# A change to a kernel

A Trainium2 kernel in Tile. Each change is traced through the code before it is run; then its result is given, and at the end why.

## The inputs

From the reference program:

~~~python
kernel_name = 'mk_adj_preln_d2_adj_512_bb5bd6'
~~~

The reference program's inputs, by name, type and shape:

~~~text
x: float32 [64, 256, 512]
adj: float32 [64, 256, 256]
L0_gnn_Wq_w: float32 [512, 512]
L0_gnn_Wq_b: float32 [512]
L0_gnn_Wk_w: float32 [512, 512]
L0_gnn_Wk_b: float32 [512]
L0_gnn_Wv_w: float32 [512, 512]
L0_gnn_Wv_b: float32 [512]
L1_gnn_W: float32 [512, 512]
L1_gnn_b: float32 [512]
~~~

## The kernel

This version passes the check below.

~~~python
from contextlib import ExitStack
import concourse.bass as bass
import concourse.tile as tile
from concourse import mybir
from concourse.bass import ts
from concourse.masks import make_identity
from concourse._compat import with_exitstack
F32 = mybir.dt.float32
AF = mybir.ActivationFunctionType
ALU = mybir.AluOpType
AX = mybir.AxisListType
@with_exitstack
def kernel_body(
    ctx: ExitStack,
    tc: tile.TileContext,
    x: bass.AP,
    adj: bass.AP,
    wq: bass.AP,
    bq: bass.AP,
    wk: bass.AP,
    bk: bass.AP,
    wv: bass.AP,
    bv: bass.AP,
    w1: bass.AP,
    b1: bass.AP,
    out: bass.AP,
):
    nc = tc.nc
    P = 128
    B, N, D = x.shape
    G = 2
    NP = B // G
    NB = N // P
    Q = 32
    NQ = P // Q
    TB = G * NB
    NT = G * N
    DC = D // P
    HD = D // 2
    EPS = 1e-5
    A11, A12, A22, S1, S2, S3, S4 = range(7)
    const = ctx.enter_context(tc.tile_pool(name="const", bufs=1))
    xp = ctx.enter_context(tc.tile_pool(name="xp", bufs=2))
    hp = ctx.enter_context(tc.tile_pool(name="hp", bufs=3))
    ap = ctx.enter_context(tc.tile_pool(name="ap", bufs=2))
    p1 = ctx.enter_context(tc.tile_pool(name="p1", bufs=1))
    p2 = ctx.enter_context(tc.tile_pool(name="p2", bufs=2))
    sm = ctx.enter_context(tc.tile_pool(name="sm", bufs=4))
    dr = ctx.enter_context(tc.tile_pool(name="dr", bufs=2, space=bass.MemoryType.DRAM))
    ps_m = ctx.enter_context(tc.tile_pool(name="ps_m", bufs=6, space=bass.MemoryType.PSUM))
    ps_k = ctx.enter_context(tc.tile_pool(name="ps_k", bufs=1, space=bass.MemoryType.PSUM))
    x_tiles, a_tiles, q_tiles = {}, {}, {}
    sub, add, mult = ALU.subtract, ALU.add, ALU.mult
    def of_graph(tile_, g):
        return tile_.rearrange("p (nb g) k -> p g nb k", g=G)[:, g]
    def in_dram(t, p, g):
        return t[G * p + g].rearrange("(nb p) k -> p nb k", p=P)
    def load_x(p):
        x_tiles[p] = xp.tile([P, TB, D], F32, tag="x", name=f"x_{p}")
        for g in range(G):
            nc.sync.dma_start(of_graph(x_tiles[p], g), in_dram(x, p, g))
    feats = {}
    def load_features(p):
        feats[p] = hp.tile([P, TB, D], F32, tag="h", name=f"h_a{p}")
        for g in range(G):
            nc.sync.dma_start(of_graph(feats[p], g), in_dram(x, p, g))
    def load_a(p):
        a_tiles[p] = ap.tile([P, TB, N], F32, tag="a", name=f"a_{p}")
        for g in range(G):
            nc.sync.dma_start(of_graph(a_tiles[p], g), in_dram(adj, p, g))
    def load_blocks(p):
        q_tiles[p] = p1.tile([P, NB, G * N // Q, Q], F32, tag="aq", name=f"aq_{p}")
        blocks = adj[G * p : G * p + G].rearrange(
            "g (j c) (kt i r) -> i c kt (g j) r", c=Q, i=NQ, r=Q
        )
        for i in range(NQ):
            nc.sync.dma_start(q_tiles[p][i * Q : (i + 1) * Q], blocks[i])
    wk_rows = p1.tile([P, DC, D], F32, tag="gT", name="wk_rows")
    wq_w1 = p1.tile([P, 7, 2, HD], F32, tag="yS", name="wq_w1")
    wq_rows = wq_w1[:, 0:DC].rearrange("p c h d -> p c (h d)")
    w1_21 = wq_w1[:, DC]
    wv_rows = p2.tile([P, DC, D], F32, tag="hT", name="wv_rows")
    w1_set = const.tile([P, 7, 2, HD], F32, tag="w1", name="w1_set")
    b_qk = const.tile([P, 2, DC], F32, tag="b_qk", name="b_qk")
    bqT, bkT = b_qk[:, 0], b_qk[:, 1]
    b1_all = const.tile([P, D], F32, tag="b1", name="b1_all")
    nc.gpsimd.dma_start(bqT, bq.rearrange("(c p) -> p c", p=P))
    nc.gpsimd.dma_start(bkT, bk.rearrange("(c p) -> p c", p=P))
    for half in range(2):
        cols = slice(half * HD, (half + 1) * HD)
        nc.sync.dma_start(
            wk_rows[:, :, cols], wk[:, cols].rearrange("(c p) d -> p c d", p=P)
        )
        nc.scalar.dma_start(
            wq_rows[:, :, cols], wq[:, cols].rearrange("(c p) d -> p c d", p=P)
        )
    load_features(0)
    load_a(0)
    nc.sync.dma_start(wv_rows, wv.rearrange("(c p) d -> p c d", p=P))
    load_features(1)
    load_a(1)
    def load_the_rest():
        load_features(2)
        spread_degrees(0)
        load_blocks(0)
        load_x(0)
        load_x(1)
        w1_view = w1.rearrange("(j t p) (i f) -> i j p t f", p=P, t=2, f=HD)
        nc.sync.dma_start(w1_set[:, A11], w1_view[0, 0])
        nc.sync.dma_start(w1_set[:, A12], w1_view[0, 1])
        nc.sync.dma_start(w1_21, w1_view[1, 0])
        nc.sync.dma_start(w1_set[:, A22], w1_view[1, 1])
        nc.sync.dma_start(b1_all, b1.partition_broadcast(P))
    ident = const.tile([P, P], F32, tag="ident", name="ident")
    make_identity(nc, ident)
    ones_sq = const.tile([P, P], F32, tag="ones_sq", name="ones_sq")
    nc.gpsimd.memset(ones_sq, 1.0)
    minus_half = const.tile([P, TB], F32, tag="mhalf", name="minus_half")
    nc.gpsimd.memset(minus_half, -0.5)
    m_set = const.tile([P, 7, 2, HD], F32, tag="m", name="m_set")
    v_set = const.tile([P, 7, 2, HD], F32, tag="wv", name="v_set")
    gb = const.tile([P, DC], F32, tag="gb", name="gb")
    c_all = ps_k.tile([P, D], F32, tag="c", name="c_all")
    b1_row = ps_k.tile([P, D], F32, tag="b1_row", name="b1_row")
    s0 = const.tile([P, 1], F32, tag="s0", name="s0")
    def weight_sums(w, w21, eng=nc.vector):
        eng.tensor_tensor(w[:, S1], w21, w[:, A22], add)
        eng.tensor_tensor(w[:, S2], w[:, S1], w[:, A11], sub)
        eng.tensor_tensor(w[:, S3], w[:, A11], w21, sub)
        eng.tensor_tensor(w[:, S4], w[:, A12], w[:, S2], sub)
    def half_of(w, w21, i, j):
        return w21 if (i, j) == (1, 0) else w[:, (A11, A12, None, A22)[2 * i + j]]
    def run_in():
        pm = ps_m.tile([P, P], F32, tag="pm", name="pm_run_in")
        for _ in range(7):
            nc.tensor.matmul(pm, ones_sq, ones_sq, start=True, stop=True)
    def merge_query_key():
        m21 = p1.tile([P, 2, HD], F32, tag="A1", name="m21")
        for half, dcs in ((0, (0, 1)), (1, (0, 1)), (0, (2, 3)), (1, (2, 3))):
            for dc in dcs:
                pm = ps_m.tile([P, HD], F32, tag="pm", name=f"pm_mT_{dc}_{half}")
                for oc in range(DC):
                    nc.tensor.matmul(
                        pm,
                        wq_rows[:, oc, ts(dc, P)],
                        wk_rows[:, oc, ts(half, HD)],
                        start=oc == 0,
                        stop=oc == DC - 1,
                    )
                copy = nc.scalar.copy if dc < 2 else nc.vector.tensor_copy
                copy(half_of(m_set, m21, half, dc // 2)[:, dc % 2, :], pm)
        weight_sums(m_set, m21)
    def weighted_rows(w, b, tag):
        acc = p1.tile([P, D], F32, tag=tag, name=f"wr_{tag}")
        nc.vector.tensor_scalar(acc, w[:, 0, :], b[:, 0:1], None, mult)
        for oc in range(1, DC):
            last = nc.vector.scalar_tensor_tensor(
                acc, w[:, oc, :], b[:, oc : oc + 1], acc, mult, add
            )
        return acc, last.ins
    def bias_products():
        bb = const.tile([P, DC], F32, tag="bb", name="bb")
        nc.vector.tensor_tensor(bb, bqT, bkT, mult)
        bs = const.tile([P, 1], F32, tag="bs", name="bs")
        nc.vector.tensor_reduce(bs, bb, AX.X, add)
        g_rows, last = weighted_rows(wk_rows, bqT, "A0")
        return bs, g_rows, last
    def bias_terms(bs, g_rows):
        pc = ps_m.tile([P, DC + 1], F32, tag="pm", name="pc_gb")
        for dc in range(DC):
            nc.tensor.matmul(
                pc[:, dc : dc + 1], g_rows[:, ts(dc, P)], ones_sq[:, 0:1], start=True, stop=True
            )
        nc.tensor.matmul(pc[:, DC : DC + 1], ones_sq, bs, start=True, stop=True)
        nc.vector.tensor_copy(gb, pc[:, 0:DC])
        nc.vector.tensor_copy(s0, pc[:, DC : DC + 1])
    def query_row(c_rows):
        nc.tensor.matmul(c_all, ones_sq, c_rows, start=True, stop=True)
    def transpose_value_weight():
        v21 = p1.tile([P, 2, HD], F32, tag="U3", name="v21")
        for dc in range(DC):
            pt = ps_m.tile([P, DC, P], F32, tag="pm", name=f"pt_wv_{dc}")
            for oc in range(DC):
                nc.tensor.transpose(pt[:, oc, :], wv_rows[:, oc, ts(dc, P)], ident)
            flat = pt.rearrange("p c o -> p (c o)")
            for half in range(2):
                nc.scalar.copy(
                    half_of(v_set, v21, half, dc // 2)[:, dc % 2, :], flat[:, ts(half, HD)]
                )
        return v21
    norms, deg, ds, terms, blocks, hTs, parts, second, sides = ({} for _ in range(9))
    flats, gTs, query_parts, weights, row_sums, turned, wTs, weight_parts, value_parts, aTs = (
        {} for _ in range(10)
    )
    node_parts = {}
    measured, offsets = [], []
    def inverse_root(src, plus, name, tag="ir_r"):
        s = sm.tile([P, TB], F32, tag="ir_s", name=f"irs_{name}")
        nc.gpsimd.tensor_scalar(s, src, plus, None, add)
        r = sm.tile([P, TB], F32, tag=tag, name=f"irr_{name}")
        nc.gpsimd.tensor_tensor(r, s, minus_half, ALU.pow)
        return r
    def scale_offset(xt, name, order, scale=None):
        mv = sm.tile([P, TB, 2], F32, tag="mv", name=f"mv_{name}")
        for t in order:
            st = sm.tile([P, 6], F32, tag="st", name=f"st_{name}_{t}")
            nc.vector.bn_stats(st, xt[:, t, :])
            last = nc.vector.bn_aggr(mv[:, t, :], st)
        measured.append(last.ins)
        rd = inverse_root(mv[:, :, 1], EPS, name)
        if scale is not None:
            rs = sm.tile([P, TB], F32, tag="rs", name=f"rs_{name}")
            nc.gpsimd.tensor_tensor(rs, rd, scale, mult)
            rd = rs
        nm = sm.tile([P, TB], F32, tag="nm", name=f"nm_{name}")
        nc.gpsimd.tensor_scalar(nm, mv[:, :, 0], -1.0, None, mult)
        nb = sm.tile([P, TB], F32, tag="nb", name=f"nb_{name}")
        offsets.append(nc.gpsimd.tensor_tensor(nb, nm, rd, mult).ins)
        return rd, nb
    def normed(h, xt, rd, nb):
        for t in range(TB):
            nc.scalar.activation(
                h[:, t, :],
                xt[:, t, :],
                AF.Relu,
                bias=nb[:, t : t + 1],
                scale=rd[:, t : t + 1],
            )
    def measure(p):
        norms[p] = scale_offset(feats[p], f"a{p}", range(TB))
    def norm_features(p):
        normed(feats[p], feats[p], *norms[p])
    def measure_again(p):
        norms[p] = scale_offset(x_tiles[p], f"b{p}", (2, 3, 0, 1), deg[p][0])
    def claim(p):
        second[p] = hp.tile([P, TB, D], F32, tag="h", name=f"h_b{p}")
    def second_norm(p):
        normed(second[p], x_tiles[p], *norms[p])
    def degrees(p):
        sums = sm.tile([P, TB], F32, tag="deg", name=f"deg_{p}")
        nc.vector.tensor_reduce(sums, a_tiles[p], AX.X, add)
        d = inverse_root(sums, 1.0, f"d{p}", "d")
        flats[p] = dr.tile([NT], F32, tag="drow", name=f"dflat_{p}")
        nc.sync.dma_start(flats[p].rearrange("(t p) -> p t", p=P), d)
        deg[p] = d, None
    def spread_degrees(p):
        row = p1.tile([P, NT], F32, tag="drow", name=f"drow_{p}")
        nc.sync.dma_start(row, flats[p].partition_broadcast(P))
        deg[p] = deg[p][0], row
    def weigh_degrees(p):
        a, (d, row) = a_tiles[p], deg[p]
        s = sm.tile([P, TB], F32, tag="s", name=f"s_{p}")
        scratch = p1.tile([P, N], F32, tag="ad", name=f"ad_{p}")
        row_of = row.rearrange("p (nb g q) -> p g nb q", g=G, q=P)
        for t in range(TB):
            nc.vector.scalar_tensor_tensor(
                scratch.rearrange("p (nb q) -> p nb q", q=P),
                a[:, t, :].rearrange("p (nb q) -> p nb q", q=P),
                1.0,
                row_of[:, t % G],
                mult,
                mult,
                accum_out=s[:, t : t + 1],
            )
        nc.vector.tensor_tensor(s, s, d, add)
        ds[p] = sm.tile([P, TB], F32, tag="ds", name=f"ds_{p}")
        nc.vector.tensor_tensor(ds[p], s, d, mult)
    def add_graph_bias(p):
        xt = x_tiles[p]
        for t in range(TB):
            nc.vector.scalar_tensor_tensor(
                xt[:, t, :], b1_row, ds[p][:, t : t + 1], xt[:, t, :], mult, add
            )
    def find_terms(p):
        acc = sm.tile([P, TB], F32, tag="ka", name=f"ka_{p}")
        scratch = p1.tile([P, D], F32, tag="gS", name=f"hc_{p}")
        for t in range(TB):
            nc.vector.scalar_tensor_tensor(
                scratch, feats[p][:, t, :], 1.0, c_all, mult, mult, accum_out=acc[:, t : t + 1]
            )
        terms[p] = sm.tile([P, TB], F32, tag="ks", name=f"ks_{p}")
        nc.vector.tensor_scalar(terms[p], acc, s0[:, 0:1], None, add)
    def turn_blocks(p):
        blocks[p] = p1.tile([P, TB, D], F32, tag="hq", name=f"hq_{p}")
        for t in range(TB):
            nc.vector.transpose(blocks[p][:, t, :], feats[p][:, t, :])
    def transpose_features(p):
        hTs[p] = p2.tile([P, DC, NT], F32, tag="hT", name=f"hT_{p}")
        for t in range(TB):
            pt = ps_m.tile([P, DC, P], F32, tag="pm", name=f"pt_h_{p}_{t}")
            for dc in range(DC):
                nc.tensor.transpose(pt[:, dc, :], feats[p][:, t, ts(dc, P)], ident)
            nc.scalar.copy(hTs[p][:, :, ts(t, P)], pt)
    def move(p, first, last):
        if first == 0:
            hTs[p] = p2.tile([P, DC, NT], F32, tag="hT", name=f"hT_{p}")
        src = blocks[p].rearrange("p t (dc j c) -> p j dc t c", j=NQ, c=Q)
        dst = hTs[p].rearrange("p dc (t i c) -> p i dc t c", i=NQ, c=Q)
        for n in range(first, last):
            i, j = n // NQ, n % NQ
            nc.scalar.copy(dst[j * Q : (j + 1) * Q, i], src[i * Q : (i + 1) * Q, j])
    def left_sums(eng, parts_, s, steps=(0, 1)):
        a11, a12, a21, a22 = parts_
        s1, s2, s4 = (s[:, i] for i in range(3))
        if 0 in steps:
            eng.tensor_tensor(s1, a21, a22, add)
            last = eng.tensor_tensor(s2, s1, a11, sub)
        if 1 in steps:
            eng.tensor_tensor(a21, a11, a21, sub)
            last = eng.tensor_tensor(s4, a12, s2, sub)
        if eng is nc.gpsimd:
            read(last)
        return a11, a12, a22, s1, s2, a21, s4
    def right_sums(eng, parts_, t):
        b11, b12, b21, b22 = parts_
        t1, t2, t4 = (t[:, i] for i in range(3))
        eng.tensor_tensor(t1, b12, b11, sub)
        eng.tensor_tensor(t2, b22, t1, sub)
        eng.tensor_tensor(b12, b22, b12, sub)
        last = eng.tensor_tensor(t4, b21, t2, sub)
        if eng is nc.gpsimd:
            read(last)
        return b11, b21, b22, t1, t2, b12, t4
    def halves(tile_):
        return [tile_[:, 2 * i : 2 * i + 2, ts(n, N)] for i in range(2) for n in range(2)]
    def find_feature_sums(p):
        hS = p1.tile([P, 3, 2, N], F32, tag="hS", name=f"hS_{p}")
        parts[p] = right_sums(nc.vector if p < 2 else nc.gpsimd, halves(hTs[p]), hS)
    def find_query_sums(p):
        gS = p1.tile([P, 3, 2, N], F32, tag="gS", name=f"gS_{p}")
        a11, a21, a12, a22 = halves(gTs[p])
        query_parts[p] = left_sums(nc.vector, (a11, a12, a21, a22), gS)
    def scale_weights(p, eng=None):
        rs = sm.tile([P, TB], F32, tag="rsum", name=f"rsum_{p}")
        nc.vector.reciprocal(rs, row_sums[p])
        for t in range(TB):
            row = weights[p][:, t // G, t % G]
            if eng:
                eng.tensor_scalar(row, row, rs[:, t : t + 1], None, mult)
            else:
                nc.scalar.mul(row, row, rs[:, t : t + 1])
    def turn_weights(p):
        turned[p] = p1.tile([P, NB, G, NB, P], F32, tag="gS", name=f"eq_{p}")
        for qb in range(NB):
            nc.vector.transpose(
                turned[p][:, qb].rearrange("p g kb k -> p (g kb k)"),
                weights[p][:, qb].rearrange("p g kb k -> p (g kb k)"),
            )
    def move_weights(p, first, last, eng=None):
        if first == 0:
            wTs[p] = p1.tile([P, NB, G, NB, P], F32, tag="wT", name=f"wT_{p}")
        src = turned[p].rearrange("p qb g kb (j c) -> p j (qb g kb) c", c=Q)
        dst = wTs[p].rearrange("p qb g kb (i c) -> p i (qb g kb) c", c=Q)
        for n in range(first, last):
            i, j = n // NQ, n % NQ
            copy = eng.tensor_copy if eng else nc.scalar.copy
            copy(dst[j * Q : (j + 1) * Q, i], src[i * Q : (i + 1) * Q, j])
    def find_weight_sums(p):
        wS = p1.tile([P, 3, G, P], F32, tag="wS", name=f"wS_{p}")
        quarters = [wTs[p][:, qb, :, kb, :] for qb in range(NB) for kb in range(NB)]
        weight_parts[p] = left_sums(nc.gpsimd, quarters, wS)
    def find_value_sums(p):
        b11, b21, b22, t1, t2, t3, t4 = value_parts[p]
        nc.gpsimd.tensor_tensor(t2, b22, t1, sub)
        read(nc.gpsimd.tensor_tensor(t4, b21, t2, sub))
    last_sums = []
    def turn_adjacency(p):
        if p < NP - 1:
            aTs[p] = p1.tile([P, NB, G, N], F32, tag="aT", name=f"aT_{p}")
        else:
            place = p2.tile([P, DC, NT], F32, tag="hT", name=f"aT_{p}")
            aTs[p] = place[:, 0:NB].rearrange("p nb (g q) -> p nb g q", g=G)
            last_sums.append(place[:, NB:DC].rearrange("p c (t g k) -> p (c t) g k", g=G, k=P))
        for kt in range(NB):
            nc.vector.transpose(
                aTs[p][:, kt].rearrange("p g q -> p (g q)"),
                q_tiles[p][:, kt].rearrange("p j r -> p (j r)"),
            )
        if p + 1 < NP:
            load_blocks(p + 1)
    def find_adjacency_sums(p):
        aT = aTs[p]
        for kt in (1, 0):
            diag = aT[:, kt, :, ts(kt, P)]
            nc.gpsimd.tensor_tensor(
                diag, diag, ident.unsqueeze(1).broadcast_to([P, G, P]), add
            )
        if p < NP - 1:
            aS = p1.tile([P, 3, G, P], F32, tag="aS", name=f"aS_{p}")
        else:
            aS = last_sums[0]
        quarters = [aT[:, j, :, ts(i, P)] for j in range(2) for i in range(2)]
        sides[p] = right_sums(nc.gpsimd, quarters, aS)
    node_sums = {}
    def find_node_sums(p, steps=(0, 1)):
        h = second[p]
        if 0 in steps:
            node_sums[p] = p1.tile([P, 3, G, HD], F32, tag="hbS", name=f"hbS_{p}")
        quarters = [h[:, j * G : j * G + G, ts(i, HD)] for i in range(2) for j in range(2)]
        eng = nc.gpsimd if p < NP - 2 else nc.vector
        node_parts[p] = left_sums(eng, quarters, node_sums[p], steps)
    def add_value_bias(p):
        nc.gpsimd.dma_start(
            x_tiles[p],
            bv.partition_broadcast(P).unsqueeze(1).broadcast_to([P, TB, D]),
            accum_op=add,
        )
    v = const.tile([P, TB, D], F32, tag="v", name="v")
    last_product = [None]
    last_read = {}
    def in_order(*args, **kwargs):
        with tc.issue_after(last_product[0]) if last_product[0] else ExitStack():
            last_product[0] = nc.tensor.matmul(*args, **kwargs).ins
    def read(ins):
        last_read[ins.ins.engine] = ins.ins
        return ins
    def temp(tag, name):
        return p1.tile([P, 2, HD], F32, tag=tag, name=f"{tag}_{name}")
    def products(name, shape, left_of, right_of, inner):
        banks = {}
        def product(bank, left, right, start=False):
            if start:
                banks[bank] = ps_m.tile(shape, F32, tag="pm", name=f"pm_{name}_{bank}")
            for r in range(2):
                for k in range(inner):
                    in_order(
                        banks[bank][:, r],
                        left_of(left, r, k),
                        right_of(right, r, k),
                        start=start and r == 0 and k == 0,
                        stop=r == 1 and k == inner - 1,
                        skip_group_check=True,
                    )
            return banks[bank]
        return product
    def query_stage(p):
        b11, b21, b22, t1, t2, t3, t4 = parts[p]
        gT = p1.tile([P, DC, NT], F32, tag="gT", name=f"gT_{p}")
        gTs[p] = gT
        product = products(
            f"g_{p}",
            [P, 2, HD],
            lambda w, r, k: m_set[:, w, k, ts(r, P)],
            lambda part, r, k: part[:, k, :],
            2,
        )
        a, u2, u3 = (temp(tag, f"g{p}") for tag in ("A1", "U2", "U3"))
        pm = {}
        def bias(i, r):
            return gb[:, 2 * i + r : 2 * i + r + 1]
        def block(i, n):
            return gT[:, 2 * i : 2 * i + 2, ts(n, N)]
        def corner(i, n, bank, more):
            for r in range(2):
                read(
                    nc.vector.scalar_tensor_tensor(
                        block(i, n)[:, r, :], bank[:, r, :], bias(i, r), more[:, r, :], add, add
                    )
                )
        def p_1():
            pm["chain"] = product(0, A11, b11, True)
            read(nc.scalar.copy(a, pm["chain"]))
        def p_5():
            pm["rest"] = product(2, S1, t1, True)
        def p_6():
            product(0, S2, t2)
            read(nc.scalar.copy(u2, pm["chain"]))
        def p_2():
            corner(0, 0, product(1, A12, b21, True), a)
        def p_7():
            product(0, S3, t3)
            read(nc.scalar.copy(u3, pm["chain"]))
            corner(1, 1, pm["rest"], u3)
        def p_4():
            product(0, A22, t4)
            for r in range(2):
                read(
                    nc.scalar.activation(
                        block(1, 0)[:, r, :], pm["chain"][:, r, :], AF.Identity, bias=bias(1, r)
                    )
                )
        def p_3():
            product(2, S4, b22)
            corner(0, 1, pm["rest"], u2)
        return {1: p_1, 2: p_2, 3: p_3, 4: p_4, 5: p_5, 6: p_6, 7: p_7}
    def value_stage(p):
        b11, b21, b22, t1, t2, t3, t4 = parts[p]
        product = products(
            f"v_{p}",
            [P, 2, HD],
            lambda part, r, k: part[:, k, ts(r, P)],
            lambda w, r, k: v_set[:, w, k, :],
            2,
        )
        pm, t = {}, {}
        vS = p1.tile([P, 3, G, HD], F32, tag="vS", name=f"vS_{p}")
        def block(i, n):
            return v[:, 2 * n : 2 * n + 2, ts(i, HD)]
        value_parts[p] = (
            *(block(0, 0), block(0, 1), block(1, 1)), *(vS[:, 0], vS[:, 1], block(1, 0), vS[:, 2])
        )
        def p_1():
            pm["chain"] = product(0, b11, A11, True)
            t["a"] = temp("A0", f"v{p}")
            read(nc.scalar.copy(t["a"], pm["chain"]))
        def p_5():
            pm["rest"] = product(2, t1, S1, True)
        def p_6():
            product(0, t2, S2)
            t["u2"] = temp("U2", f"v{p}")
            read(nc.scalar.copy(t["u2"], pm["chain"]))
        def p_2():
            side = product(1, b21, A12, True)
            read(nc.vector.tensor_tensor(block(0, 0), side, t["a"], add))
        def p_7():
            product(0, t3, S3)
            u3 = temp("A1", f"v{p}")
            read(nc.scalar.copy(u3, pm["chain"]))
            read(nc.vector.tensor_tensor(block(1, 1), pm["rest"], u3, add))
        def p_4():
            product(0, t4, A22)
            read(nc.vector.tensor_tensor(vS[:, 0], pm["chain"], block(0, 0), sub))
            read(nc.vector.tensor_tensor(block(1, 0), block(1, 1), pm["chain"], sub))
        def p_3():
            product(2, b22, S4)
            read(nc.vector.tensor_tensor(block(0, 1), pm["rest"], t["u2"], add))
        return {1: p_1, 2: p_2, 3: p_3, 4: p_4, 5: p_5, 6: p_6, 7: p_7}
    def score_stage(p):
        a11, a12, a22, s1, s2, s3, s4 = query_parts[p]
        b11, b21, b22, t1, t2, t3, t4 = parts[p]
        e = p1.tile([P, NB, G, NB, P], F32, tag="e", name=f"e_{p}")
        sums = sm.tile([P, TB], F32, tag="esum", name=f"esum_{p}")
        weights[p], row_sums[p] = e, sums
        product = products(
            f"s_{p}",
            [P, G, P],
            lambda part, g, k: part[:, k, ts(g, P)],
            lambda part, g, k: part[:, k, ts(g, P)],
            2,
        )
        pm = {}
        def block(qb, kb):
            return e[:, qb, :, kb, :]
        first, u2, u3, c22 = block(0, 0), block(0, 1), block(1, 0), block(1, 1)
        def exponentials(qb, kb, scores):
            for g in range(G):
                t = qb * G + g
                read(
                    nc.scalar.activation(
                        block(qb, kb)[:, g], scores[:, g], AF.Exp, bias=terms[p][:, t : t + 1]
                    )
                )
        def mask(qb):
            for g in range(G):
                t = qb * G + g
                row = e[:, qb, g].rearrange("p kb k -> p (kb k)")
                read(
                    nc.vector.scalar_tensor_tensor(
                        row, row, 1.0, a_tiles[p][:, t, :], mult, mult, accum_out=sums[:, t : t + 1]
                    )
                )
        def p_1():
            pm[0] = product(0, a11, b11, True)
            read(nc.scalar.copy(first, pm[0]))
        def p_6():
            pm[1] = product(1, s2, t2, True)
            read(nc.vector.tensor_tensor(u2, pm[1], first, add))
        def p_5():
            pm[2] = product(2, s1, t1, True)
        def p_7():
            product(1, s3, t3)
            read(nc.vector.tensor_tensor(u3, pm[1], first, add))
            read(nc.vector.tensor_tensor(c22, pm[2], u3, add))
        def p_2():
            product(0, a12, b21)
            exponentials(0, 0, pm[0])
            exponentials(1, 1, c22)
        def p_4():
            pm[3] = product(3, a22, t4, True)
            read(nc.vector.tensor_tensor(u3, pm[3], u3, add))
            exponentials(1, 0, u3)
        def p_3():
            product(2, s4, b22)
            read(nc.vector.tensor_tensor(u2, pm[2], u2, add))
            exponentials(0, 1, u2)
            mask(1)
            mask(0)
        return {1: p_1, 2: p_2, 3: p_3, 4: p_4, 5: p_5, 6: p_6, 7: p_7}
    def output_stage(p):
        a11, a12, a22, s1, s2, s3, s4 = weight_parts[p]
        b11, b21, b22, t1, t2, t3, t4 = value_parts[p]
        xt = x_tiles[p]
        product = products(
            f"o_{p}",
            [P, G, HD],
            lambda part, g, k: part[:, g, :],
            lambda part, g, k: part[:, g, :],
            1,
        )
        pm = {}
        def block(n, i):
            return xt[:, n * G : n * G + G, ts(i, HD)]
        def into(n, i, bank):
            read(nc.vector.tensor_tensor(block(n, i), bank, block(n, i), add))
        def by_way_of(tag, n, i):
            more = temp(tag, f"o{p}")
            read(nc.scalar.copy(more, pm["chain"]))
            eng = nc.gpsimd if p < NP - 1 else nc.vector
            read(eng.tensor_tensor(block(n, i), block(n, i), more, add))
        def p_1():
            pm["chain"] = product(0, a11, b11, True)
            by_way_of("A0", 0, 0)
        def p_5():
            pm["rest"] = product(2, s1, t1, True)
            into(1, 1, pm["rest"])
        def p_6():
            product(0, s2, t2)
            by_way_of("A1", 0, 1)
        def p_2():
            into(0, 0, product(1, a12, b21, True))
        def p_7():
            product(0, s3, t3)
            by_way_of("U3" if p < NP - 1 else "U2", 1, 1)
        def p_4():
            product(0, a22, t4)
            into(1, 0, pm["chain"])
        def p_3():
            product(2, s4, b22)
            into(0, 1, pm["rest"])
        return {1: p_1, 2: p_2, 3: p_3, 4: p_4, 5: p_5, 6: p_6, 7: p_7}
    def neighbour_stages(p):
        xt, d = x_tiles[p], deg[p][0]
        a11, a12, a22, s1, s2, s3, s4 = node_parts[p]
        c11, c21, c22, u1, u2, u3, u4 = sides[p]
        yS = p1.tile([P, 7, 2, N], F32, tag="yS", name=f"yS_{p}")
        b11, b21, b22, t1, t2, t3, t4 = (yS[:, i] for i in range(7))
        pm, t = {}, {}
        l_banks = {}
        def gather(bank, left, right, start=False):
            if start:
                l_banks[bank] = ps_m.tile([P, 2, G, P], F32, tag="pm", name=f"pm_l_{p}_{bank}")
            for fi in range(2):
                for g in range(G):
                    in_order(
                        l_banks[bank][:, fi, g, :],
                        left[:, g, ts(fi, P)],
                        right[:, g, :],
                        start=start and fi == 0 and g == 0,
                        stop=fi == 1 and g == 1,
                        skip_group_check=True,
                    )
            return l_banks[bank].rearrange("p f g i -> p f (g i)")
        product = products(
            f"w_{p}",
            [P, 2, HD],
            lambda part, r, k: part[:, k, ts(r, P)],
            lambda w, r, k: w1_set[:, w, k, :],
            2,
        )
        def block(i, n):
            return xt[:, n * G : n * G + G, ts(i, HD)]
        def factor(n, r):
            return d[:, n * G + r : n * G + r + 1]
        def into(i, n, bank):
            for r in range(G):
                to = block(i, n)[:, r, :]
                read(
                    nc.vector.scalar_tensor_tensor(
                        to, bank[:, r, :], factor(n, r), to, mult, add
                    )
                )
        def by_way_of(tag, i, n, behind=None):
            more = temp(tag, f"w{p}")
            for r in range(G):
                read(nc.scalar.mul(more[:, r, :], pm["w"][:, r, :], factor(n, r)))
            with tc.issue_after(behind) if behind else ExitStack():
                read(nc.gpsimd.tensor_tensor(block(i, n), block(i, n), more, add))
        def l_1():
            pm["l"] = gather(0, a11, c11, True)
            read(nc.scalar.copy(b11, pm["l"]))
        def l_2():
            side = gather(1, a12, c21, True)
            read(nc.vector.tensor_tensor(b11, side, b11, add))
        def l_6():
            gather(0, s2, u2)
            t["part"] = temp("U3", f"l{p}")
            read(nc.vector.tensor_tensor(t["part"], pm["l"], b11, sub))
        def l_5():
            pm["rest"] = gather(2, s1, u1, True)
        def l_7():
            gather(0, s3, u3)
            three = temp("A0", f"l{p}")
            read(nc.scalar.copy(three, pm["l"]))
            read(nc.vector.tensor_tensor(b22, pm["rest"], three, add))
            read(nc.gpsimd.tensor_tensor(t2, b22, t["part"], sub))
        def l_4():
            gather(0, a22, u4)
            read(nc.scalar.copy(b21, pm["l"]))
        def l_3():
            gather(2, s4, c22)
            read(nc.vector.tensor_tensor(t2, t2, pm["rest"], sub))
            read(nc.vector.tensor_tensor(t1, pm["rest"], t["part"], add))
            read(nc.gpsimd.tensor_tensor(t3, t2, b11, sub))
            read(nc.gpsimd.tensor_tensor(t4, b21, t2, sub))
        def w_1():
            pm["w"] = product(0, b11, A11, True)
            by_way_of("A1", 0, 0)
        def w_2():
            into(0, 0, product(1, b21, A12, True))
        def w_6():
            product(0, t2, S2)
            by_way_of("U2", 0, 1, offsets[-1] if p == NP - 2 else None)
        def w_5():
            pm["w_rest"] = product(2, t1, S1, True)
            into(1, 1, pm["w_rest"])
            if p == NP - 1:
                into(0, 1, pm["w_rest"])
        def w_7():
            product(0, t3, S3)
            by_way_of("U3", 1, 1)
        def w_3():
            if p < NP - 1:
                product(2, b22, S4)
                into(0, 1, pm["w_rest"])
                return
            for r in range(G):
                bank = ps_m.tile([P, HD], F32, tag="pm", name=f"pm_w_{p}_{3 + r}")
                for k in range(2):
                    in_order(
                        bank, b22[:, k, ts(r, P)], w1_set[:, S4, k, :], start=k == 0, stop=k == 1
                    )
                to = block(0, 1)[:, r, :]
                read(nc.vector.scalar_tensor_tensor(to, bank, factor(1, r), to, mult, add))
        def w_4():
            product(0, t4, A22)
            into(1, 0, pm["w"])
        return (
            {1: l_1, 2: l_2, 3: l_3, 4: l_4, 5: l_5, 6: l_6, 7: l_7},
            {1: w_1, 2: w_2, 3: w_3, 4: w_4, 5: w_5, 6: w_6, 7: w_7},
        )
    def store(p):
        xt = x_tiles[p]
        if p < NP - 1:
            for g in range(G):
                nc.sync.dma_start(in_dram(out, p, g), of_graph(xt, g))
            return
        for i, n in ((0, 0), (1, 1), (1, 0), (0, 1)):
            for g in range(G):
                (nc.sync, nc.scalar)[g].dma_start(
                    out[G * p + g, n * P : (n + 1) * P, ts(i, HD)], xt[:, n * G + g, ts(i, HD)]
                )
    def run(order, stages, work=None):
        begun = {}
        for token in order.split():
            letter, number = token[0], int(token[1])
            if letter not in begun:
                made = stages[letter]()
                if letter in "lwLW":
                    pair = "lw" if letter in "lw" else "LW"
                    begun[pair[0]], begun[pair[1]] = made
                else:
                    begun[letter] = made
            begun[letter][number]()
            todo = [c for c in (work or {}).get(token, ()) if c[1] < NP]
            if todo:
                with ExitStack() as behind:
                    for ins in last_read.values():
                        behind.enter_context(tc.issue_after(ins))
                    for call, p, *more in todo:
                        call(p, *more)
    def later(stage, p):
        return lambda: stage(p)
    def around(p):
        neighbours = later(neighbour_stages, p)
        return {
            "g": later(query_stage, p + 1),
            "o": later(output_stage, p),
            "v": later(value_stage, p + 1),
            "s": later(score_stage, p + 1),
            "l": neighbours,
            "w": neighbours,
        }
    def work_around(p):
        work = {
            "g1": [(move_weights, p, 8, 16)],
            "g6": [(find_weight_sums, p), (move, p + 2, 0, 4), (claim, p), (load_features, p + 3)],
            "g7": [(move, p + 2, 4, 6)],
            "o5": [(weigh_degrees, p + 1)],
            "o6": [(move, p + 2, 6, 10), (find_terms, p + 2)],
            "o7": [(move, p + 2, 10, 12), (degrees, p + 2), (add_value_bias, p + 1)],
            "v1": [(move, p + 2, 12, 16)],
            "o3": [(find_adjacency_sums, p), (measure_again, p)],
            "v5": [(find_query_sums, p + 1)],
            "v7": [(second_norm, p), (find_node_sums, p)],
            "v3": [(find_value_sums, p + 1)],
            "s3": [(spread_degrees, p + 2), (load_a, p + 3)],
            "l7": [(measure, p + 3)],
            "l4": [(scale_weights, p + 1)],
            "l3": [(find_feature_sums, p + 2)],
            "w2": [(turn_weights, p + 1)],
            "w6": [(norm_features, p + 3)],
            "w5": [(turn_adjacency, p + 1)],
            "w7": [(move_weights, p + 1, 0, 8)],
            "w3": [(turn_blocks, p + 3)],
            "w4": [(add_graph_bias, p), (store, p), (load_x, p + 2)],
        }
        if p == 0:
            work["g6"] = [(find_weight_sums, 0), (claim, 0), (load_features, 3)]
            work["g7"] = []
            work["o5"] = []
            work["o6"] = [(norm_features, 2), (find_terms, 1), (turn_blocks, 2)]
            work["o7"] = [
                (move, 2, 0, 2),
                (degrees, 2),
                (add_value_bias, 1),
            ]
            work["v1"] = [(move, 2, 2, 7)]
            work["v6"] = [(move, 2, 7, 11)]
            work["v7"] = [(move, 2, 11, 16)] + work["v7"]
            work["v3"] += [(lambda p: weight_sums(w1_set, w1_21, nc.gpsimd), 0)]
            work["l6"] = [(weigh_degrees, 1), (spread_degrees, 2), (load_a, 3)]
            work["s3"] = []
        if p == 1:
            work["g2"] = [(find_terms, 2)]
        return work
    run_in()
    bs, g_rows, last = bias_products()
    with tc.issue_after(last):
        measure(0)
        with tc.issue_after(measured[-1]):
            degrees(0)
        measure(1)
        load_the_rest()
        c_rows, last = weighted_rows(wq_rows, bkT, "U2")
    with tc.issue_after(last):
        merge_query_key()
    bias_terms(bs, g_rows)
    norm_features(0)
    transpose_features(0)
    v21 = transpose_value_weight()
    query_row(c_rows)
    find_feature_sums(0)
    run(
        "g1 g5 g6 g2 g7 v1 g4 g3 v5 v6 s1 s6 s5 s7 s2 s4 s3 v7 v2 v4 v3",
        {
            "g": later(query_stage, 0),
            "v": later(value_stage, 0),
            "s": later(score_stage, 0),
        },
        {
            "g1": [(lambda p: weight_sums(v_set, v21), 0)],
            "g6": [(norm_features, 1)],
            "g2": [(degrees, 1)],
            "g7": [(turn_blocks, 1), (find_terms, 0)],
            "g4": [(move, 1, 0, 6)],
            "g3": [(find_query_sums, 0)],
            "v6": [(move, 1, 6, 7)],
            "s1": [(move, 1, 7, 12)],
            "s3": [(scale_weights, 0, nc.vector), (turn_weights, 0), (load_a, 2)],
            "v7": [(move, 1, 12, 16), (find_feature_sums, 1), (add_value_bias, 0)],
            "v2": [(move_weights, 0, 0, 8)],
            "v3": [
                (turn_adjacency, 0),
                (weigh_degrees, 0),
                (spread_degrees, 1),
                (measure, 2),
                (find_value_sums, 0),
                (lambda p: nc.scalar.copy(b1_row, b1_all), 0),
            ],
        },
    )
    for p in range(NP - 2):
        run(
            "g1 g5 g6 g2 g7 o1 o5 g4 o6 g3 o2 o7 v1 o4 o3 v5 v6 v2 v7 s1 s6 v4 s5 v3 s7 "
            "l1 s2 l2 s4 l6 s3 l5 l7 w1 l4 l3 w2 w6 w5 w7 w3 w4",
            around(p),
            work_around(p),
        )
    p = NP - 2
    ends = later(neighbour_stages, NP - 1)
    run(
        "g1 g5 g6 g2 g7 o1 o5 g4 o6 g3 o2 o7 v1 o4 o3 v5 v6 s1 s6 s5 s7 s2 s4 s3 v7 v2 v4 v3 "
        "l1 l2 l6 l5 l7 O1 l4 O5 l3 O6 O2 O7 O3 O4 w1 w2 w6 w5 w7 w3 L1 L2 "
        "w4 L6 L5 L7 W1 L4 L3 W2 W6 W5 W7 W4 W3",
        {**around(p), "O": later(output_stage, NP - 1), "L": ends, "W": ends},
        {
            "g1": [(move_weights, p, 8, 16)],
            "g6": [(find_weight_sums, p)],
            "o5": [(weigh_degrees, p + 1), (turn_adjacency, p + 1)],
            "o7": [(add_value_bias, p + 1)],
            "o3": [(find_adjacency_sums, p), (find_query_sums, p + 1)],
            "s1": [(find_adjacency_sums, p + 1)],
            "s6": [(measure_again, p)],
            "s3": [(scale_weights, p + 1, nc.vector), (turn_weights, p + 1)],
            "v7": [
                (claim, p),
                (second_norm, p),
                (find_node_sums, p, (0,)),
                (move_weights, p + 1, 0, 8, nc.gpsimd),
            ],
            "l2": [(find_node_sums, p, (1,))],
            "v3": [(move_weights, p + 1, 8, 12)],
            "l1": [
                (move_weights, p + 1, 12, 16),
                (find_weight_sums, p + 1),
                (find_value_sums, p + 1),
            ],
            "O4": [(measure_again, p + 1)],
            "w7": [(claim, p + 1), (second_norm, p + 1), (find_node_sums, p + 1, (0,))],
            "w4": [(find_node_sums, p + 1, (1,))],
            "L7": [(add_graph_bias, p), (store, p)],
            "L3": [(add_graph_bias, p + 1)],
            "W3": [(store, p + 1)],
        },
    )
_INS = [
    "x",
    "adj",
    "L0_gnn_Wq_w",
    "L0_gnn_Wq_b",
    "L0_gnn_Wk_w",
    "L0_gnn_Wk_b",
    "L0_gnn_Wv_w",
    "L0_gnn_Wv_b",
    "L1_gnn_W",
    "L1_gnn_b",
]
_OUTS = [((64, 256, 512), "float32")]
def kernel(**inputs):
    import numpy as _np
    import concourse.bacc as _bacc
    import concourse.tile as _tile
    from concourse import mybir as _mybir
    from concourse.bass_utils import run_bass_kernel_spmd as _run
    nc = _bacc.Bacc("TRN2", target_bir_lowering=False, num_devices=1)
    arrays, args = {}, []
    for name in _INS:
        a = _np.ascontiguousarray(inputs[name])
        arrays[f"in_{name}_dram"] = a
        args.append(nc.dram_tensor(f"in_{name}_dram", a.shape, _mybir.dt.from_np(a.dtype), kind="ExternalInput").ap())
    for i, (shape, dtype) in enumerate(_OUTS):
        dt = _mybir.dt.from_np(_np.dtype(dtype))
        args.append(nc.dram_tensor(f"out_{i}_dram", shape, dt, kind="ExternalOutput").ap())
    with _tile.TileContext(nc) as tc:
        kernel_body(tc, *args)
    r = _run(nc, [arrays], core_ids=[0])
    got = tuple(r.results[0][f"out_{i}_dram"] for i in range(len(_OUTS)))
    return got[0]
~~~

## The check

Each version is built for the chip and then run in the instruction-level simulator with its race detector on. The run must end, and the outputs must be finite and agree with the reference within bounds. A version can fail by a data race, a semaphore race, a deadlock, NaN or inf, wrong values, a read of memory that it has not written, or a refusal by the build. The simulator fills memory that was never written with NaN and refuses most reads of bytes that still belong to an earlier tile. Tile gives a tile its slot at its first write; tiles of one tag take their slots in the order in which the code first writes them, while other ready work may be reordered; a deadlock over slots is found when the kernel is built. The race detector takes semaphore waits and drains, with what follows from them, as order. Queue order serves between TensorE's matmuls and transposes, except in the row-tile case below; on another engine it does not order a compute instruction's write after an earlier compute instruction's read, whatever the distance. It also counts as data races, when nothing orders them, two engines on one PSUM bank and 32-partition quadrant, reads included; two matmuls from different row tiles of one tiling mode into one bank and quadrant; and two Pool instructions in which different Q7 cores both read or both write the same 16 partitions, the cores being counted from each operand's start partition. A wait on an engine's compute instruction covers its earlier compute instructions. Most reads of SBUF or PSUM bytes last written under another tensor's name are refused, padding included.

## Change 1, to the kernel above

~~~diff
--- before.py
+++ after.py
@@ -299,14 +299,15 @@
         for n in range(first, last):
             i, j = n // NQ, n % NQ
             nc.scalar.copy(dst[j * Q : (j + 1) * Q, i], src[i * Q : (i + 1) * Q, j])
-    def left_sums(eng, parts_, s, steps=(0, 1)):
+    def left_sums(eng, parts_, s, steps=(0, 1, 2)):
         a11, a12, a21, a22 = parts_
         s1, s2, s4 = (s[:, i] for i in range(3))
         if 0 in steps:
             eng.tensor_tensor(s1, a21, a22, add)
             last = eng.tensor_tensor(s2, s1, a11, sub)
         if 1 in steps:
-            eng.tensor_tensor(a21, a11, a21, sub)
+            (nc.gpsimd if len(steps) == 1 else eng).tensor_tensor(a21, a11, a21, sub)
+        if 2 in steps:
             last = eng.tensor_tensor(s4, a12, s2, sub)
         if eng is nc.gpsimd:
             read(last)
@@ -392,7 +393,7 @@
         quarters = [aT[:, j, :, ts(i, P)] for j in range(2) for i in range(2)]
         sides[p] = right_sums(nc.gpsimd, quarters, aS)
     node_sums = {}
-    def find_node_sums(p, steps=(0, 1)):
+    def find_node_sums(p, steps=(0, 1, 2)):
         h = second[p]
         if 0 in steps:
             node_sums[p] = p1.tile([P, 3, G, HD], F32, tag="hbS", name=f"hbS_{p}")
@@ -881,7 +882,7 @@
     run(
         "g1 g5 g6 g2 g7 o1 o5 g4 o6 g3 o2 o7 v1 o4 o3 v5 v6 s1 s6 s5 s7 s2 s4 s3 v7 v2 v4 v3 "
         "l1 l2 l6 l5 l7 O1 l4 O5 l3 O6 O2 O7 O3 O4 w1 w2 w6 w5 w7 w3 L1 L2 "
-        "w4 L6 L5 L7 W1 L4 L3 W2 W6 W5 W7 W4 W3",
+        "L6 L5 L7 W1 L4 L3 w4 W6 W5 W7 W2 W4 W3",
         {**around(p), "O": later(output_stage, NP - 1), "L": ends, "W": ends},
         {
             "g1": [(move_weights, p, 8, 16)],
@@ -897,8 +898,9 @@
                 (second_norm, p),
                 (find_node_sums, p, (0,)),
                 (move_weights, p + 1, 0, 8, nc.gpsimd),
+                (find_node_sums, p, (1,)),
             ],
-            "l2": [(find_node_sums, p, (1,))],
+            "l6": [(find_node_sums, p, (2,))],
             "v3": [(move_weights, p + 1, 8, 12)],
             "l1": [
                 (move_weights, p + 1, 12, 16),
@@ -906,10 +908,16 @@
                 (find_value_sums, p + 1),
             ],
             "O4": [(measure_again, p + 1)],
-            "w7": [(claim, p + 1), (second_norm, p + 1), (find_node_sums, p + 1, (0,))],
-            "w4": [(find_node_sums, p + 1, (1,))],
-            "L7": [(add_graph_bias, p), (store, p)],
-            "L3": [(add_graph_bias, p + 1)],
+            "w6": [
+                (claim, p + 1),
+                (second_norm, p + 1),
+                (find_node_sums, p + 1, (0,)),
+                (find_node_sums, p + 1, (1,)),
+            ],
+            "L6": [(find_node_sums, p + 1, (2,))],
+            "L4": [(add_graph_bias, p)],
+            "w4": [(store, p)],
+            "W6": [(add_graph_bias, p + 1)],
             "W3": [(store, p + 1)],
         },
     )
~~~

### Trace

**Step 1. The hunks.**
- `left_sums`: the default becomes `steps=(0, 1, 2)`. The in-place `a21 = a11 - a21` becomes step 1, on Pool when `len(steps) == 1`. `s4` becomes step 2.
- `find_node_sums`: same default. It touches tag `hbS` and the tiles `second[p]`.
- The last run's token string moves `w4` from just after `L2` to just after `L3`, and `W2` to just before `W4`. This touches PE order, PSUM tag `pm`, and tags `yS`, `A1`, `U2`, `U3`, `A0`.
- Work table: `(find_node_sums, p, (1,))` joins `v7`, and step 2 goes to `l6`.
- Work table: claim, norm and steps 0 and 1 of `p + 1` move from `w7`/`w4` to `w6`, and step 2 goes to `L6`.
- Work table: `add_graph_bias(p)` goes to `L4`, `store(p)` to `w4`, and `add_graph_bias(p + 1)` to `W6`.

Here B = 64, so NP = 32. In the last run p = 30 and p + 1 = 31.

**Step 2. Is `last` always bound in `left_sums`?** With `steps=(1,)` no line assigns it. The only use is `if eng is nc.gpsimd: read(last)`. Single-step calls come from `find_node_sums` with p = 30 and 31, where `eng = nc.gpsimd if p < NP - 2 else nc.vector` gives Vector. Calls on Pool pass no `steps` or all three, so `last` is bound by step 2. No Python error arises.

**Step 3. Is the Pool subtraction legal and correctly ordered?** Both inputs and the output are quarters of `second[p]`, an SBUF tile of pool `hp`, all F32 over 128 partitions. The Trainium skill bars Pool from PSUM, and no PSUM operand is present. Step 0 reads `a21` into `s1` on Vector before Pool overwrites `a21`. This is a write after a read on another engine, which Tile tracks and covers with a semaphore. In and out have the same pattern, so core k reads and writes only its own 16 partitions.

**Step 4. Are the sums written before they are read?** For p = 30, `s3` (the overwritten `a21`) is written after `v7` and first read in `l_7`. `s4` is written after `l6` and first read in `l_3`; the string has `l6 l5 l7 O1 l4 O5 l3`. For p = 31, `node_parts[31]` is set after `w6`, before `L1` calls `neighbour_stages(31)`. Its `s4` is written after `L6` and read in `L3`. `hbS_31` takes the one `hbS` slot from `hbS_30`, whose last reader is `l3`, earlier in PE order. These accesses hold.

**Step 5. Does moving the bias or the store change the values?** `add_graph_bias(30)` adds into `x_tiles[30]` after `L4`, before `w_4` adds into block (1, 0). The additions commute up to rounding. `store(30)` is called after `w4`, the last token to update that tile. `add_graph_bias(31)` after `W6` comes after `second_norm(31)` has been written in the code, and `store(31)` stays at `W3`.

**Step 6. PSUM slots.** `pm` has 6 slots. Around `W1` the live ones are the `w` chain (held until `w4`), the `L` chain, the `L2` side bank, the `L5` bank and the `W` chain. That makes five at most, and the side bank is freed by `l_2`'s add. The bank count alone blocks nothing.

**Step 7. SBUF slots of `yS` across the moved `w4`.** `p1` is opened with `bufs=1`, and `neighbour_stages` does `yS = p1.tile([P, 7, 2, N], F32, tag="yS", name=f"yS_{p}")`. So `yS_30` and `yS_31` share a single slot. The parts are `b11, b21, b22, t1, t2, t3, t4 = (yS[:, i] for i in range(7))`, so `t4` is `yS[:, 6]`. `w_4` for p = 30 runs `product(0, t4, A22)`, whose left operand is `part[:, k, ts(r, P)]`. Its four matmuls therefore read `yS_30`, and `yS_30` is not released before they finish.

The first write of `yS_31` is in `L1`: `read(nc.scalar.copy(b11, pm["l"]))`. That copy must wait for the slot, hence for `w4`'s four matmuls.

**Step 8. Did the old order survive this?** Its string was `w3 L1 L2 w4 L6`. `L1` and `L2` put matmuls into two fresh PSUM banks from `node_parts[31]` and `sides[31]`, none of which is in `yS_31`. PE could reach `w4` while the ACT copy of `L1` waited. After `w4`, the slot was free, the copy ran, and `L6` followed. No cycle closed there.

**Step 9. Can PE reach `w4` in the new order?** The string is now `L1 L2 L6 L5 L7 W1 L4 L3 w4`. Every product goes through `in_order`, which wraps each matmul in `tc.issue_after(last_product[0])`. Each matmul is thus held behind the previous one, and the scheduler cannot lift `w4` ahead of `L6`.

`l_6` begins with `gather(0, s2, u2)` without `start`, into `l_banks[0]`, the bank that `L1`'s copy reads. The matmuls of `L6` overwrite that bank's sum and so must wait for the copy. The cycle is:
- `L1`'s copy into `yS_31` waits for the `yS` slot, held by `yS_30`;
- the release of `yS_30` waits for the matmuls of `w4`;
- those matmuls come after the matmuls of `L6` in the enforced PE order;
- the matmuls of `L6` wait for `L1`'s copy to read bank 0.

**Step 10. Is there a second edge in case the first is doubted?** `W1` runs `product(0, b11, A11, True)`, which reads `b11` of `yS_31` on PE before `w4`. That data is produced only after the slot is granted. The same cycle closes through a true read after write.

**Step 11. Could the slot be freed some other way?** Only `wq_w1` and the `yS_p` tiles carry tag `yS`, and the diff alters neither the pool's `bufs` nor the tag. The release depends on all accessors, and `w4` is still an accessor. Nothing breaks the cycle.

**Step 12. Other moved tokens.** `W2` after `W7` reads `b21`, written in `L4`, into its own bank 1. `W6` reads `t2` after `L3` has written it. Neither adds a fault.

**Step 13. Weighing.** The sums on Pool, the PSUM count and the bias moves hold. The single `yS` slot with `w4` placed behind `L6` and `W1` makes a cycle on every schedule, since both the slot order and the PE order are fixed by the code. The forecast is a deadlock over slots, found while the kernel is built.

Verdict before the run: it deadlocks (chance of passing: 3 in 100).

### Result

The version deadlocked.

~~~text
DeadlockException: Deadlock detected!
Tile yS_31_14463 (needed by I-14469, InstTensorCopy from kernel.py::681) is waiting for a slot of tag 'yS' of pool 'p1' (bufs=1); all of that tag's slots are held by yS_30_14299.
If the tiles on a line above must be live at the same time, raise bufs= for their tag or give some of them another tag.
  line 952, in kernel: with _tile.TileContext(nc) as tc:
~~~

## Trying a fix

Step 9 found it: `yS_31_14463`, needed by I-14469 (the copy in `l_1`), waits for the one `yS` slot (bufs=1) held by `yS_30_14299`. With `w4` kept late, both must live together; `m_set`, dead after the last query stage and equal in shape, supplies the room.

~~~diff
--- before.py
+++ after.py
@@ -634,5 +634,8 @@
         a11, a12, a22, s1, s2, s3, s4 = node_parts[p]
         c11, c21, c22, u1, u2, u3, u4 = sides[p]
-        yS = p1.tile([P, 7, 2, N], F32, tag="yS", name=f"yS_{p}")
+        if p < NP - 1:
+            yS = p1.tile([P, 7, 2, N], F32, tag="yS", name=f"yS_{p}")
+        else:
+            yS = m_set
         b11, b21, b22, t1, t2, t3, t4 = (yS[:, i] for i in range(7))
         pm, t = {}, {}
~~~

The copy in `l_1` then waits only for query matmuls that precede it by far, so `L6` and `W1` no longer depend on `w4`. HD and N are both 256, no space is added, and five of six `pm` slots suffice. The other temporaries are released without `w4`. The risk is a second fault hidden by the build's stop, chiefly in the Pool subtraction beside the Pool moves; a pass is still the likelier outcome. Chance of passing: 84 in 100.

The patched version passed the check.

The pass confirms that `m_set`, last read in the query stages, can hold the seven parts for the last pair; it was not run on a chip. The patch cures the fault and keeps `w4` late, giving up nothing of the change. The forecast's "waits only for query matmuls" is too narrow: the copy reads `pm["l"]`, so it waits for the matmuls of `L1` too. The feared second fault did not show.

## Why change 1 failed

Two rules decide this: Tile gives a tile its slot at its first write, and `tc.issue_after(last_product[0])` fixes the matmul order in the code. In the passing kernel `w4` stood before `L6`, so of the last pair's neighbour products PE had only `L1` and `L2` ahead of it. Neither needs the copy into the newer tile, and the slot came free.

On a chip. The build stops while the instructions are being ordered, so no program exists and nothing reaches a chip.

The trace in hindsight. Step 7 found the shared slot and step 9 closed the cycle, with step 10 giving a second edge through `W1`.

One wording is false. Step 9: "The matmuls of `L6` overwrite that bank's sum". `gather(0, s2, u2)` leaves `start=False`, so they add to it; the wait for the copy stays.

Recounted and right: NP = 32, four matmuls in `w_4`, `t4` as `yS[:, 6]`, one `yS` slot, at most five `pm` banks around `W1`.

No step rested on left-out lines. The patched version keeps the token string and the moved work, so its pass agrees with steps 2 to 6 and 12.

To carry over. When a reorder interleaves two iterations that share a `bufs=1` tag, check that no use of the older tile comes, in the enforced order, behind an instruction that waits for the newer tile's first write.
